# A change to a kernel

A Trainium2 kernel in raw Bass. Each change is traced through the code before it is run; then its result is given, and at the end why.

## The inputs

From the reference program:

~~~python
kernel_name = 'mk_conv_attn_hybrid_d2_conv_nchw512_r4_6087c5'
~~~

The reference program's inputs, by name, type and shape:

~~~text
x: float32 [32, 128, 32, 32]
L0_conv_gn_w: float32 [128]
L0_conv_gn_b: float32 [128]
L0_conv_qkv_w: float32 [384, 128]
L0_conv_qkv_b: float32 [384]
L0_conv_proj_w: float32 [128, 128]
L0_conv_proj_b: float32 [128]
L1_attn_in_proj_w: float32 [384, 128]
L1_attn_in_proj_b: float32 [384]
L1_attn_out_w: float32 [128, 128]
L1_attn_out_b: float32 [128]
L1_attn_ln1_g: float32 [128]
L1_attn_ln1_b: float32 [128]
L1_attn_w1: float32 [512, 128]
L1_attn_b1: float32 [512]
L1_attn_w2: float32 [128, 512]
L1_attn_b2: float32 [128]
L1_attn_ln2_g: float32 [128]
L1_attn_ln2_b: float32 [128]
L1_ffn_kernel: float32 [128, 128]
L1_ffn_bias: float32 [128]
L1_ffn_input_scale: float32 [1]
L1_ffn_kernel_scale: float32 [1]
L1_ffn_output_grad_scale: float32 [1]
~~~

## The kernel

This version passes the check below. Parts that the changes do not touch are left out, as marked.

~~~python
from contextlib import ExitStack
import concourse.bass as bass
import numpy as np
from concourse import mybir
F32 = mybir.dt.float32
F16 = mybir.dt.float16
BF16 = mybir.dt.bfloat16
I32 = mybir.dt.int32
ALU = mybir.AluOpType
ACT = mybir.ActivationFunctionType
X = mybir.AxisListType.X
IMAGES, C, N = 32, 128, 1024
P = 128
HALF = 512
HT = HALF // P
MT = N // P
GROUP = C // 32
HEADS, HD, WIN = 8, 16, 32
FF = 4 * C
FT = FF // P
# ... lines 21 to 65 stand in the diff
LAYER_USES = ("turn_in", "q", "k", "v", "score0", "score1", "pv0", "out", "turn_mid", "up0", "up1",
              "up2", "up3", "down", "turn_q", "ffn")
RELEASE = {
    "qg": ("qg_lo", 2, False), "kg": ("kg_lo", 2, False), "vg": ("vg_lo", 2, False),
    "turn_x": ("xt_made", 2, False), "max": ("max_out", 2 * MT, False), "shift": ("shift_made", 2, False),
    "st": ("p_made", 2 * MT, False), "gn1": ("gn_mean", 1, False), "gn2": ("gn_veps", 1, False),
    "turn_in": ("x_lo", 1, True), "q": ("q_lo", 1, True), "k": ("k_lo", 1, True), "v": ("v_lo", 1, True),
    "score0": ("sub_made", 2, True), "score1": ("sub_made", 2, True), "pv0": ("o_lo", 1, True),
    "out": ("y1_made", 1, True), "turn_mid": ("m_lo", 1, True), "up0": ("hid_made", FT, True),
    "up1": ("hid_made", FT, True), "up2": ("hid_made", FT, True), "up3": ("hid_made", FT, True),
    "down": ("y2_made", 1, True), "turn_q": ("qt_made", 1, True), "ffn": ("o_made", 1, True),
# ... lines 77 to 95 stand in the diff
        for name, index, off in steps:
            if (name, index) in BANK:
                b, img = BANK[name, index], i + off
                if b in holder:
                    pname, pindex, pimg = holder[b]
# ... lines 101 to 112 stand in the diff
    with ctx:
        def sb(name, shape, dt=F32):
            return ctx.enter_context(nc.sbuf_tensor(name, shape, dt))
        def sem(name):
            return ctx.enter_context(nc.semaphore(name))
        QG, KG, VG, PROJ, Q, K, V, OUT, PVG = range(9)
        wh, wl = sb("wh", [P, 9, P], F16), sb("wl", [P, 9, P], BF16)
        w1h, w1l = sb("w1h", [P, FF], F16), sb("w1l", [P, FF], BF16)
        w2h, w2l = sb("w2h", [P, FT, P], F16), sb("w2l", [P, FT, P], BF16)
        kh, kl = sb("kh", [P, P], F16), sb("kl", [P, P], BF16)
        cols = sb("cols", [P, 26])
        (QGB, KGB, VGB, PROJB, GNW, GNB, QB, KB, VB, LN1B, FFNB, B1) = range(12)
        B1F, BFB, LN1G, S_IN, S_K, R_IN, R_K, S_BOTH = 15, 19, 20, 21, 22, 23, 24, 25
# ... lines 126 to 150 left out
        qgh, qgl = sb("qgh", [P, N], F16), sb("qgl", [P, N], F16)
        kgh, kgl = sb("kgh", [P, N], F16), sb("kgl", [P, N], F16)
        vgh, vgl = sb("vgh", [P, MT, PVW], F16), sb("vgl", [P, MT, P], F16)
        cm = sb("cm", [P, MT, 2])
# ... lines 155 to 157 left out
        shift = sb("shift", [P, 2, HT, P], BF16)
# ... lines 159 to 165 left out
        xh, xl = sb("xh", [P, 2, HALF], F16), sb("xl", [P, 2, HALF], F16)
# ... lines 167 to 189 left out
        def bank(name, index):
            return ps[:, BANK[name, index], :]
        def tiles(ap):
            return ap.rearrange("p (a b) -> p a b", b=P)
        s = {n: sem(n) for n in """weights_in const_made const_mask setup_dve setup_mm
            x_in gn_stats gn_mv gn_mm gn_mean gn_diff gn_var gn_veps gn_pow gn_scale gn_neg gn_coef h32_made h_hi h_lo
            qg_mm kg_mm vg_mm turn_x_mm qg_hi kg_hi vg_hi qg_lo kg_lo vg_lo xt_made
            max_mm max_out cmax_made chi_made cparts_made shift_turned shift_made
            st_mm p_made p_hi0 p_hi1 p_lo pv_mm rsum_made t_made
            turn_in_mm turn_mid_mm x_hi x_lo q_mm k_mm v_mm
            q_hi q_lo k_hi k_lo v_hi v_lo score_mm smax_made sub_made exp_made ssum_made srec_made prob_made
            et_made pt_hi pt_lo pv_win_mm o_hi o_lo out_mm y1_made r1_made m_hi m_lo
            up_mm hid_made hid_hi hid_lo down_mm y2_made t2a_made t2b_made t2_made scaled clipped
            expo_made expo_low u_made rounded qz_made turn_q_mm qt_made ffn_mm o_made""".split()}
        s.update({n: sem(n) for h in range(2) for n in (f"keys_in{h}", f"probs_in{h}0", f"probs_in{h}1", f"stored{h}")})
        s.update({f"{n}{k}": sem(f"{n}{k}") for k in range(4) for n in ("ln_stats", "ln_mv", "ln_veps", "ln_pow", "ln_shift", "norm_made")})
        def upto(unit, k=1, per=1, step=1):
            return (unit * per + k) * step
        def due(value):
# ... lines 209 to 218 stand in the diff
            iteration("second", 1, True, True, True)
            with engine.Fori(2, images - 1) as i:
                iteration("steady", i, True, True, True)
            iteration("last", images - 1, True, True, False)
            iteration("tail", images, False, True, False)
        @block.sync
        def _(sp):
            def load(dst, src):
                sp.dma_start(dst, src).then_inc(s["weights_in"], 16)
            def prologue():
                sp.dma_start(x_sb[:, :], a["x"][0]).then_inc(s["x_in"], 16)
                load(wraw[:, QG:QG + 2, :].rearrange("p a b -> p (a b)"), a["qkv_w_t"][:, 0:2 * P])
                load(wraw[:, VG, :], a["v_w"])
# ... lines 232 to 237 left out
                with nc.allow_non_contiguous_dma("short vectors, once"):
                    for at, width, name in ((QGB, 3, "qkv_b"), (PROJB, 1, "proj_b"), (GNW, 1, "gn_w"), (GNB, 1, "gn_b"),
                                            (QB, 3, "in_b"), (LN1B, 1, "ln1_b"), (FFNB, 1, "ffn_b"), (B1, FT, "b1"),
                                            (LN1G, 1, "ln1_g")):
                        load(cols[:, at:at + width], a[name].rearrange("(t p) -> p t", p=P))
                    load(col(S_IN), a["s_in"].partition_broadcast(P))
                    load(col(S_K), a["s_k"].partition_broadcast(P))
                for at, name in ((BO, "out_b"), (RG1, "ln1_g"), (RB1, "ln1_b"), (RB2, "b2"), (RG2, "ln2_g"),
                                 (RBL2, "ln2_b"), (PROJR, "proj_b")):
                    load(rows[:, at, :], a[name].partition_broadcast(P))
            def place_keys(kind, img, h):
                sp.wait_ge(s["k_hi"], upto(2 * img + h))
                sp.wait_ge(s["k_lo"], upto(2 * img + h))
                for head in range(HEADS):
                    mine = slice(HD * head, HD * (head + 1))
                    sp.dma_start(kbd[mine, h, head, :, :], kk[mine, h, :, :]).then_inc(s[f"keys_in{h}"], 16)
            def place_probs(pair):
                def step(kind, img, h):
                    sp.wait_ge(s["pt_hi"], upto(2 * img + h, pair + 1, per=2))
                    sp.wait_ge(s["pt_lo"], upto(2 * img + h, pair + 1, per=2))
                    for w in range(4):
                        mine = slice(WIN * w, WIN * (w + 1))
                        for part in range(2):
# ... lines 261 to 267 stand in the diff
        def _(pool):
            g = nc.gpsimd
            def prologue():
                for tile, value in ((identf, 0.0), (identh, 0.0), (sel, 0.0), (group_mean, 1.0 / GROUP), (halfpow, -0.5)):
                    g.memset(tile[:], value).then_inc(s["const_made"], 1)
                pool.wait_ge(s["const_made"], 5)
                for tile in (identf, identh):
                    g.affine_select(out=tile[:], in_=tile[:], compare_op=ALU.not_equal, fill=1.0, base=0,
                                    pattern=[[-1, P]], channel_multiplier=1).then_inc(s["const_mask"], 1)
                gm = group_mean[:].rearrange("p (a b) -> p a b", b=GROUP)
                g.affine_select(out=gm, in_=gm, compare_op=ALU.is_ge, fill=0.0, base=0,
                                pattern=[[-GROUP, P // GROUP], [0, GROUP]], channel_multiplier=1).then_inc(s["const_mask"], 1)
# ... lines 280 to 286 left out
                for tile, value in ((cparts[:], 0.0), (minus1[:], -1.0), (vgh[:], 1.0), (ones, 1.0), (ones16[:], 1.0), (shift[:], 0.0)):
                    g.memset(tile, value).then_inc(s["const_made"], 1)
                gn2(None, 0, 0)
                for tile in (vh, vl, kbd, ptbd):
                    g.memset(tile[:], 0.0).then_inc(s["const_made"], 1)
            def gn2(kind, img, _):
# ... lines 293 to 298 left out
                g.tensor_tensor(hl[:], h32[:], hh[:], ALU.subtract).then_inc(s["h_lo"], 1)
            def st(kind, img, c):
                pool.wait_ge(s[f"p_hi{c % 2}"], upto(img, c // 2 + 1, per=MT))
                if due(value := upto(img, c + 1 - PRING, per=2 * MT)):
# ... lines 303 to 313 left out
            def power_step(k):
                def step(kind, img, h):
                    power(2 * img + h, k, h)
                return step
            def place_lo(pair):
                def step(kind, img, h):
                    n = 2 * img + h
                    pool.wait_ge(s["pt_hi"], upto(n, pair + 1, per=2))
                    if due(value := upto(img - 1, 8, per=8, step=16)):
                        pool.wait_ge(s[f"probs_in{h}{pair}"], value)
                    g.tensor_tensor(pt[:, h, pair, 1, :], et[:, h, :], pt[:, h, pair, 0, :],
                                    ALU.subtract).then_inc(s["pt_lo"], 1)
                return step
            def norm_mid(kind, img, h):
# ... lines 328 to 331 left out
                def step(kind, img, h):
                    n = 2 * img + h
                    pool.wait_ge(s["hid_hi"], upto(n, f + 1, per=FT))
                    if due(value := upto(n - 1)):
                        pool.wait_ge(s["down_mm"], value)
                    g.tensor_tensor(fl[:, f, :], hid[:, f % 2, :], fh[:, f, :], ALU.subtract).then_inc(s["hid_lo"], 1)
                return step
            def norm_out(kind, img, h):
                n = 2 * img + h
                g.tensor_tensor(t[:, h], t[:, h], row(RBL2), ALU.add).then_inc(s["t2b_made"], 1)
                pool.wait_ge(s["norm_made2"], upto(n))
                g.tensor_tensor(y[:, h], y[:, h], row(RG2), ALU.mult).then_inc(s["t2a_made"], 1)
# ... lines 344 to 350 stand in the diff
        @block.scalar
        def _(act):
            sc = nc.scalar
            def prologue():
                gn2(None, 0, 0)
            def gn2(kind, img, _):
                act.wait_ge(s["gn_coef"], upto(img))
                act.wait_ge(s["x_in"], upto(img, step=16))
                if due(value := upto(img - 1, 2, per=2)):
                    act.wait_ge(s["vg_mm"], value)
                sc.activation(hh[:], x_sb[:], ACT.Identity, bias=gt(GBIAS), scale=gt(GSCALE)).then_inc(s["h_hi"], 1)
            def load_x(kind, img, _):
# ... lines 363 to 369 left out
            def normalise(dst, src, k):
                def step(kind, img, h):
                    act.wait_ge(s[f"ln_shift{k}"], upto(2 * img + h))
                    for j in range(HT):
                        last = sc.activation(dst[:, h, P * j:P * (j + 1)] if dst is z else dst[:, h, j, :], src[:, h, j, :],
                                             ACT.Identity, bias=nshift[:, h, j:j + 1], scale=rstd[:, h, j:j + 1])
                    last.then_inc(s[f"norm_made{k}"], 1)
                return step
            def global_hi(name, dst, bias):
                def step(kind, img, c):
                    act.wait_ge(s[name + "_mm"], upto(img, c + 1, per=2))
                    sc.activation(dst[:, HALF * c:HALF * (c + 1)], bank(name, c), ACT.Identity,
                                  bias=col(bias)).then_inc(s[name + "_hi"], 1)
# ... lines 383 to 389 stand in the diff
                act.wait_ge(s["st_mm"], upto(img, c + 1, per=2 * MT))
                if due(value := upto(img, c + 1 - PRING, per=2 * MT)):
                    act.wait_ge(s["p_lo"], value)
                sc.activation(p32[:, c % PRING, :], bank("st", c), ACT.Exp, scale=C ** -0.5).then_inc(s["p_made"], 1)
                if c % 2 == 0:
                    act.wait_ge(s["p_made"], upto(img, c + 1, per=2 * MT))
                    if due(value := upto(img, c + 1 - PRING, per=2 * MT)):
                        act.wait_ge(s["pv_mm"], value)
                    sc.activation(ph[:, c % PRING, :], p32[:, c % PRING, :], ACT.Copy).then_inc(s["p_hi0"], 1)
            def turned_hi(name, signal):
                def step(kind, img, h):
                    n = 2 * img + h
                    act.wait_ge(s[name + "_mm"], upto(n))
                    sc.activation(xh[:, h, :], bank(name, h), ACT.Copy).then_inc(s[signal], 1)
                return step
            def q(kind, img, h):
                act.wait_ge(s["q_mm"], upto(2 * img + h))
                sc.activation(qh[:, h, :], bank("q", h), ACT.Identity, bias=col(QB)).then_inc(s["q_hi"], 1)
            def k(kind, img, h):
                n = 2 * img + h
                act.wait_ge(s["k_mm"], upto(n))
                if due(value := upto(img - 1, HEADS, per=HEADS, step=16)):
                    act.wait_ge(s[f"keys_in{h}"], value)
                sc.activation(kk[:, h, 0, :], bank("k", h), ACT.Identity, bias=col(KB)).then_inc(s["k_hi"], 1)
# ... lines 414 to 420 stand in the diff
                    mine = slice(HD * odd, HD * (odd + 1))
                    dst = vh[:, h, odd].rearrange("p a (b c) -> p (a b) c", c=2 * HD)
                    last = sc.activation(dst[:, :, mine], src[:, :, mine], ACT.Copy)
                last.then_inc(s["v_hi"], 1)
            def score(pair):
                def step(kind, img, h):
                    act.wait_ge(s["sub_made"], upto(2 * img + h, pair + 1, per=2))
                    sc.activation(e[:, h, :], e[:, h, :], ACT.Exp, scale=HD ** -0.5).then_inc(s["exp_made"], 1)
                return step
            def place_hi(pair):
                def step(kind, img, h):
                    n = 2 * img + h
# ... lines 433 to 437 left out
            def pv1(kind, img, h):
                act.wait_ge(s["pv_win_mm"], upto(2 * img + h))
                sc.activation(oh[:, h, :], bank("pv0", h), ACT.Copy).then_inc(s["o_hi"], 1)
# ... lines 441 to 448 left out
                    if due(value := upto(n - 1)):
                        act.wait_ge(s["down_mm"], value)
                    sc.activation(fh[:, f, :], hid[:, f % 2, :], ACT.Copy).then_inc(s["hid_hi"], 1)
                return step
            def turn_q(kind, img, h):
                act.wait_ge(s["turn_q_mm"], upto(2 * img + h))
                sc.activation(qt[:, h, :], bank("turn_q", h)[:, 0:HALF // 2].bitcast(BF16), ACT.Copy).then_inc(s["qt_made"], 1)
            def ffn(kind, img, h):
                n = 2 * img + h
                act.wait_ge(s["ffn_mm"], upto(n))
                if due(value := upto(img - 1, step=16)):
                    act.wait_ge(s[f"stored{h}"], value)
# ... lines 461 to 467 stand in the diff
                      "turn_mid": turned_hi("turn_mid", "m_hi"), "up0": up(0), "up1": up(1), "up2": up(2),
                      "up3": up(3), "turn_q": turn_q, "ffn": ffn}, prologue)
        @block.vector
        def _(dve):
            v_ = nc.vector
            setup = [0]
            def link(ins):
                setup[0] += 1
                ins.then_inc(s["setup_dve"], 1)
                dve.wait_ge(s["setup_dve"], setup[0])
            def prologue():
                gn0(None, 0, 0)
# ... lines 480 to 484 left out
                gn1(None, 0, 0)
                gn2(None, 0, 0)
                dve.wait_ge(s["setup_mm"], 1)
                for w in (QG, KG, Q, K, V, OUT):
# ... lines 489 to 521 left out
            def gn0(kind, img, _):
# ... lines 523 to 528 left out
            def gn1(kind, img, _):
                dve.wait_ge(s["gn_mm"], upto(img, 1, per=2))
                v_.tensor_copy(gt(GMEAN), bank("gn1", 0)[:, 0:1]).then_inc(s["gn_mean"], 1)
# ... lines 532 to 535 left out
            def gn2(kind, img, _):
                dve.wait_ge(s["gn_mm"], upto(img, 2, per=2))
                v_.tensor_scalar(gt(GEPS), bank("gn2", 0)[:, 0:1], EPS, None, ALU.add).then_inc(s["gn_veps"], 1)
# ... lines 539 to 545 left out
                if due(value := upto(img - 1)):
                    dve.wait_ge(s["h_lo"], value)
                v_.tensor_scalar(h32[:], x_sb[:], gt(GSCALE), gt(GBIAS), ALU.mult, ALU.add).then_inc(s["h32_made"], 1)
            def global_lo(name, hi, lo, bias):
                def step(kind, img, c):
                    dve.wait_ge(s[name + "_hi"], upto(img, c + 1, per=2))
                    part = slice(HALF * c, HALF * (c + 1))
                    v_.scalar_tensor_tensor(lo[:, part], bank(name, c), col(bias), hi[:, part], ALU.add,
                                            ALU.subtract).then_inc(s[name + "_lo"], 1)
                return step
            def vg(kind, img, c):
                dve.wait_ge(s["vg_hi"], upto(img, c + 1, per=2))
                part = slice(HT * c, HT * (c + 1))
                v_.tensor_tensor(vgl[:, part, :], tiles(bank("vg", c)), vgh[:, part, 0:C], ALU.subtract).then_inc(s["vg_lo"], 1)
            def turn_x(kind, img, c):
                dve.wait_ge(s["turn_x_mm"], upto(img, c + 1, per=2))
                v_.tensor_tensor(xt[:, c], tiles(bank("turn_x", c)), row(PROJR), ALU.add).then_inc(s["xt_made"], 1)
# ... lines 563 to 569 stand in the diff
                v_.tensor_copy(chi[:], cmax[:]).then_inc(s["chi_made"], 1)
                dve.wait_ge(s["chi_made"], upto(img, c + 1, per=2))
                if due(value := upto(img, c, per=2)):
# ... lines 573 to 578 stand in the diff
            def st(kind, img, c):
                if c % 2 == 0:
                    return
                dve.wait_ge(s["p_made"], upto(img, c + 1, per=2 * MT))
                if due(value := upto(img, c + 1 - PRING, per=2 * MT)):
                    dve.wait_ge(s["pv_mm"], value)
                v_.tensor_copy(ph[:, c % PRING, :], p32[:, c % PRING, :]).then_inc(s["p_hi1"], 1)
            def pv(kind, img, c):
                if c % MT != MT - 1:
                    return
                h = c // MT
                dve.wait_ge(s["pv_mm"], upto(img, c + 1, per=2 * MT))
                acc = ps[:, PV_BANKS[0]:PV_BANKS[1] + 1, 0:2 * PVW].rearrange("p a (b c) -> p a b c", c=PVW)
# ... lines 592 to 596 left out
                for j in range(HT):
                    last = v_.scalar_tensor_tensor(t[:, h, j, :], acc[:, j // 2, j % 2, 0:C], rsum[:, j // 2, j % 2:j % 2 + 1],
# ... lines 599 to 612 left out
            def ln_in(kind, img, h):
# ... lines 614 to 631 left out
            def v(kind, img, h):
                dve.wait_ge(s["v_hi"], upto(2 * img + h))
                src = bank("v", h).rearrange("p (b c) -> p b c", c=2 * HD)
                for odd in range(2):
# ... lines 636 to 638 left out
                    last = v_.tensor_tensor(lo[:, :, mine], src[:, :, mine], hi[:, :, mine], ALU.subtract)
# ... lines 640 to 668 left out
            def pv1(kind, img, h):
                dve.wait_ge(s["o_hi"], upto(2 * img + h))
                v_.tensor_tensor(ol[:, h, :], bank("pv0", h), oh[:, h, :], ALU.subtract).then_inc(s["o_lo"], 1)
# ... lines 672 to 677 left out
            def down(kind, img, h):
# ... lines 679 to 681 left out
                v_.tensor_tensor(y[:, h], tiles(bank("down", h)), res[:, h], ALU.add).then_inc(s["y2_made"], 1)
                dve.wait_ge(s["y2_made"], upto(n))
                variance(y, n, 2, h)
            def ln_q(kind, img, h):
                dve.wait_ge(s["t2_made"], upto(2 * img + h))
                variance(t, 2 * img + h, 3, h)
            def quant(kind, img, h):
                n = 2 * img + h
                dve.wait_ge(s["norm_made3"], upto(n))
                v_.tensor_scalar(z[:, h], z[:, h], E4M3_MAX, -E4M3_MAX, ALU.min, ALU.max).then_inc(s["clipped"], 1)
                dve.wait_ge(s["clipped"], upto(n))
                v_.tensor_scalar(expo[:].bitcast(I32), z[:, h].bitcast(I32), EXP_MASK, None, ALU.bitwise_and).then_inc(s["expo_made"], 1)
                dve.wait_ge(s["expo_made"], upto(n))
                v_.tensor_scalar(expo[:], expo[:], E4M3_MIN_NORMAL, None, ALU.max).then_inc(s["expo_low"], 1)
                dve.wait_ge(s["expo_low"], upto(n))
                v_.scalar_tensor_tensor(z[:, h], expo[:], ROUND_3_BITS, z[:, h], ALU.mult, ALU.add).then_inc(s["rounded"], 1)
# ... lines 698 to 706 stand in the diff
                      "quant": quant}, prologue)
        @block.tensor
        def _(pe):
            mm = nc.tensor.matmul
            def claim(kind, img, name, index):
                if (kind, name, index) not in before:
                    return
                pname, pindex, back = before[kind, name, index]
                signal, per, by_half = RELEASE[pname]
                if by_half:
                    k = int(pname[-1]) + 1 if per > 1 else 1
                    pe.wait_ge(s[signal], upto(2 * (img - back) + pindex, k, per=per))
                else:
# ... lines 720 to 722 left out
            def three(dst, lhi, llo, rhi, rlo, first=True, last=True, **kw):
                mm(dst, lhi, rhi, start=first, stop=False, **kw)
                mm(dst, lhi, rlo, start=False, stop=False, **kw)
                return mm(dst, llo, rhi, start=False, stop=last, **kw)
            def prologue():
                gn1(None, 0, 0)
# ... lines 729 to 736 left out
                gn2(None, 0, 0)
                pe.wait_ge(s["setup_dve"], SETUP_STEPS)
            def gn1(kind, img, _):
                claim(kind or "prologue", img, "gn1", 0)
# ... lines 741 to 743 left out
                mm(bank("gn1", 0)[:, 0:1], group_mean[:], gmv[:, 0:1], start=True, stop=True).then_inc(s["gn_mm"], 1)
            def gn2(kind, img, _):
                claim(kind or "prologue", img, "gn2", 0)
                pe.wait_ge(s["gn_var"], upto(img))
                mm(bank("gn2", 0)[:, 0:1], group_mean[:], gt(GVAR), start=True, stop=True).then_inc(s["gn_mm"], 1)
            def project(name, w):
                def step(kind, img, c):
                    claim(kind, img, name, c)
                    pe.wait_ge(s["h_hi"], upto(img))
                    pe.wait_ge(s["h_lo"], upto(img))
                    part = slice(HALF * c, HALF * (c + 1))
                    three(bank(name, c), wh[:, w, :], wl[:, w, :], hh[:, part], hl[:, part]).then_inc(s[name + "_mm"], 1)
# ... lines 756 to 761 stand in the diff
                last.then_inc(s["vg_mm"], 1)
            def turn_x(kind, img, c):
                claim(kind, img, "turn_x", c)
                for j in range(HT):
                    part = slice(HALF * c + P * j, HALF * c + P * (j + 1))
                    last = nc.tensor.transpose(bank("turn_x", c)[:, P * j:P * (j + 1)], x_sb[:, part], identf[:])
                last.then_inc(s["turn_x_mm"], 1)
            def row_max(kind, img, c):
                claim(kind, img, "max", c)
                pe.wait_ge(s["qg_hi"], upto(img, c // MT + 1, per=2))
                pe.wait_ge(s["kg_hi"], upto(img, c % 2 + 1, per=2))
                mm(bank("max", c), qgh[:, P * (c // 2):P * (c // 2 + 1)], kgh[:, HALF * (c % 2):HALF * (c % 2 + 1)],
                   start=True, stop=True).then_inc(s["max_mm"], 1)
            def turn_shift(kind, img, c):
                claim(kind, img, "shift", c)
                pe.wait_ge(s["cparts_made"], upto(img, c + 1, per=2))
                nc.tensor.transpose(bank("shift", c)[:, 0:P], cparts[:], identf[:]).then_inc(s["shift_turned"], 1)
            def st(kind, img, c):
                h, j = divmod(c, MT)
                claim(kind, img, "st", c)
# ... lines 782 to 785 left out
                mm(bank("st", c), minus1[:], shift[:, h].rearrange("p a b -> p (a b)"), start=True, stop=False)
                three(bank("st", c), kgh[:, keys], kgl[:, keys], qgh[:, queries], qgl[:, queries],
                      first=False).then_inc(s["st_mm"], 1)
            def pv(kind, img, c):
                h, j = divmod(c, MT)
# ... lines 791 to 794 left out
                pe.wait_ge(s[f"p_hi{c % 2}"], upto(img, c // 2 + 1, per=MT))
                pe.wait_ge(s["p_lo"], upto(img, c + 1, per=2 * MT))
                for q in range(HT):
                    b, at = PV_BANKS[q // 2], PVW * (q % 2)
                    part = slice(P * q, P * (q + 1))
                    mm(ps[:, b, at:at + PVW], ph[:, c % PRING, part], vgh[:, j, :], start=j == 0 and q % 2 == 0,
                       stop=False, skip_group_check=True)
                    mm(ps[:, b, at:at + C], ph[:, c % PRING, part], vgl[:, j, :], start=False, stop=False,
                       skip_group_check=True)
                    last = mm(ps[:, b, at:at + PVW], pl[:, c % PRING, part], vgh[:, j, :], start=False,
                              stop=j == MT - 1, skip_group_check=True)
                last.then_inc(s["pv_mm"], 1)
            def turn(name, src, k):
                def step(kind, img, h):
                    n = 2 * img + h
                    claim(kind, img, name, h)
                    pe.wait_ge(s[f"norm_made{k}"], upto(n))
                    for j in range(HT):
                        last = nc.tensor.transpose(bank(name, h)[:, P * j:P * (j + 1)], src[:, h, j, :], identf[:])
# ... lines 814 to 828 stand in the diff
                last.then_inc(s["v_mm"], 1)
            def score(pair):
                def step(kind, img, h):
                    n = 2 * img + h
                    name = f"score{pair}"
                    claim(kind, img, name, h)
                    pe.wait_ge(s["q_lo"], upto(n))
                    pe.wait_ge(s[f"keys_in{h}"], upto(img, HEADS, per=HEADS, step=16))
                    for tt in range(2):
                        for m, (left, part) in enumerate(((qh, 0), (qh, 1), (ql, 0))):
                            for w in range(4):
                                tok = P * (2 * pair + tt) + WIN * w
# ... lines 841 to 845 left out
            def pv_win(pair):
                def step(kind, img, h):
                    n = 2 * img + h
                    if pair == 0:
                        claim(kind, img, "pv0", h)
                        pe.wait_ge(s["v_lo"], upto(n))
                    pe.wait_ge(s[f"probs_in{h}{pair}"], upto(img, 8, per=8, step=16))
                    for j in (2 * pair, 2 * pair + 1):
                        for m, (val, part, odd) in enumerate(((vh, 0, 0), (vl, 0, 0), (vh, 1, 0), (vh, 0, 1), (vl, 0, 1), (vh, 1, 1))):
                            for two in range(4):
                                head = 2 * two + odd
                                last = mm(ps[WIN * two:WIN * (two + 1), BANK["pv0", h], P * j:P * (j + 1)],
# ... lines 858 to 863 left out
            def out_proj(kind, img, h):
# ... lines 865 to 867 left out
                for j in range(HT):
                    part = slice(P * j, P * (j + 1))
                    last = three(bank("out", h)[:, part], oh[:, h, part], ol[:, h, part], wh[:, OUT, :], wl[:, OUT, :],
                                 first=False, last=j == HT - 1)
# ... lines 872 to 879 left out
            def down(kind, img, h):
                n = 2 * img + h
                claim(kind, img, "down", h)
                bias_first(bank("down", h), BIAS_DOWN)
                pe.wait_ge(s["hid_lo"], upto(n, FT, per=FT))
                for j in range(HT):
                    part = slice(P * j, P * (j + 1))
                    for f in range(FT):
                        last = three(bank("down", h)[:, part], fh[:, f, part], fl[:, f, part], w2h[:, f, :], w2l[:, f, :],
                                     first=False, last=f == FT - 1 and j == HT - 1)
                last.then_inc(s["down_mm"], 1)
            def turn_q(kind, img, h):
                claim(kind, img, "turn_q", h)
                pe.wait_ge(s["qz_made"], upto(2 * img + h))
                dst = bank("turn_q", h)[:, 0:HALF // 2].bitcast(BF16)
                for j in range(HT):
                    last = nc.tensor.transpose(dst[:, P * j:P * (j + 1)], qz[:, h, j, :], identh[:])
                last.then_inc(s["turn_q_mm"], 1)
            def ffn(kind, img, h):
                n = 2 * img + h
                claim(kind, img, "ffn", h)
                pe.wait_ge(s["qt_made"], upto(n))
                for j in range(HT):
                    part = slice(P * j, P * (j + 1))
                    dst = bank("ffn", h)[:, part]
                    mm(dst, t[:, h, j, :], identf[:], is_transpose=True, start=True, stop=False)
# ... lines 906 to 912 stand in the diff
                     "up3": up(3), "down": down, "turn_q": turn_q, "ffn": ffn}, prologue)
SETUP_STEPS = 2 + 12 + 6 + 2 * 10 + 1 + 4 + 2 + 3 + 1 + 5 + 1 + 2
def kernel(**inputs):
    import concourse.bacc as _bacc
    from concourse.bass_utils import run_bass_kernel_spmd as _run
    def arr(name):
        return np.ascontiguousarray(inputs[name])
    qkv_w = arr("L0_conv_qkv_w")
    arrays = {
        "x": arr("x").reshape(IMAGES, C, N),
        "qkv_w_t": np.ascontiguousarray(qkv_w.T), "v_w": np.ascontiguousarray(qkv_w[2 * C:]),
        "proj_w_t": np.ascontiguousarray(arr("L0_conv_proj_w").T),
# ... lines 925 to 934 left out
    aps = {n: nc.dram_tensor("in_" + n, v.shape, F32, kind="ExternalInput").ap() for n, v in arrays.items()}
    out = nc.dram_tensor("out_y", (IMAGES, C, N), F32, kind="ExternalOutput").ap()
    build(nc, aps, out)
    r = _run(nc, [{"in_" + n: v for n, v in arrays.items()}], core_ids=[0])
    return r.results[0]["out_y"].reshape(IMAGES, C, 32, 32)
~~~

## The check

Each version is built for the chip and then run in the instruction-level simulator with its race detector on. The run must end, and the outputs must be finite and agree with the reference within bounds. A version can fail by a data race, a semaphore race, a deadlock, NaN or inf, wrong values, a read of memory that it has not written, or a refusal by the build. The simulator fills memory that was never written with NaN and refuses most reads of bytes that still belong to an earlier tile.

## Change 1, to the kernel above

~~~diff
--- before.py
+++ after.py
@@ -21,45 +21,42 @@
 PVW = C + 1
 SLOTS = 24
 FIRST_ST = 8
-PV_LAG = 2
 PRING = 4
 EPS = 1e-5
 E4M3_MAX = 448.0
 EXP_MASK = 0x7F800000
 E4M3_MIN_NORMAL = 2.0 ** -6
 ROUND_3_BITS = 1.5 * 2.0 ** 20
-STEPS = [("ln_in", 0), ("norm_in", 1), ("turn_in", 2), ("q", 3), ("k", 3), ("v", 4), ("score0", 5),
-         ("prob0", 6), ("score1", 6), ("place0", 7), ("prob1", 7), ("place1", 8), ("pv0", 10), ("pv1", 11),
-         ("out", 12), ("norm_mid", 13), ("turn_mid", 14), ("up0", 15), ("up1", 15), ("up2", 16), ("up3", 16),
-         ("down", 17), ("norm_out", 18), ("ln_q", 19), ("quant", 20), ("turn_q", 21), ("ffn", 22)]
-def schedule():
-    slots = [[] for _ in range(SLOTS)]
-    def put(slot, name, index):
-        slots[slot % SLOTS].append((name, index, slot // SLOTS))
-    for c in range(2):
-        put(0, "qg", c)
-        put(0, "kg", c)
-        put(3, "turn_x", c)
-        put(2, "vg", c)
-    for c in range(2 * MT):
-        put(FIRST_ST + c, "st", c)
-        put(FIRST_ST + c + PV_LAG, "pv", c)
-    chunk = 0
-    for slot, count in zip(range(1, 8), (1, 2, 2, 3, 3, 3, 2)):
-        for _ in range(count):
-            put(slot, "max", chunk)
-            chunk += 1
-            if chunk in (MT, 2 * MT):
-                put(slot + (chunk == MT), "shift", chunk // MT - 1)
+TIMES = {
+    "qg": (0.0, 1.0), "kg": (0.1, 1.1), "vg": (2.2, 2.6), "turn_x": (3.3, 4.3),
+    "max": tuple(2.0 + 0.65 * c for c in range(MT)) + tuple(8.3 + 0.9 * c for c in range(MT)),
+    "maxima": (7.1, 15.2), "shift": (7.5, 15.7), "st": tuple(8.0 + c for c in range(2 * MT)),
+    "load_x": 14.5, "gn0": 17.5, "gn1": 18.5, "gn2": 20.5,
+}
+PV_AFTER = 2.2
+LAYER_TIMES = {
+    "ln_in": 0.3, "norm_in": 1.2, "turn_in": 2.4, "k": 3.5, "q": 4.1, "v": 4.5, "score0": 5.6, "prob0": 6.4,
+    "score1": 6.5, "place0": 7.3, "prob1": 7.4, "place1": 8.3, "pv0": 10.3, "pv1": 11.3, "out": 12.4,
+    "norm_mid": 13.3, "turn_mid": 14.3, "up0": 15.4, "up1": 15.5, "up2": 16.4, "up3": 16.5, "down": 18.1,
+    "norm_out": 18.9, "ln_q": 19.7, "quant": 20.3, "turn_q": 21.3, "ffn": 22.1,
+}
+LATER = {"pe": 0.0, "act": 0.1, "dve": 0.2, "pool": 0.3, "sp": 0.3}
+LATER_STEP = {}
+def order(engine):
+    found = []
+    def put(name, index, at):
+        at += LATER[engine] + LATER_STEP.get((engine, name), 0.0)
+        found.append((at % SLOTS, name, index, int(at // SLOTS)))
+    for name, times in TIMES.items():
+        for index, at in enumerate(times if isinstance(times, tuple) else (times,)):
+            put(name, index, at)
+            if name == "st":
+                put("pv", index, at + PV_AFTER)
     for h in range(2):
-        for name, offset in STEPS:
-            put(FIRST_ST + MT * (h + 1) + PV_LAG - 1 + offset, name, h)
-    put(14, "load_x", 0)
-    put(17, "gn0", 0)
-    put(18, "gn1", 0)
-    put(20, "gn2", 0)
-    return slots
-SCHEDULE = schedule()
+        for name, at in LAYER_TIMES.items():
+            put(name, h, FIRST_ST + MT * (h + 1) + 1 + at)
+    return [(name, index, lag) for _, name, index, lag in sorted(found, key=lambda x: x[0])]
+ORDER = {engine: order(engine) for engine in LATER}
 NEXT = ("load_x", "gn0", "gn1", "gn2")
 GLOBAL_BANKS, LAYER_BANKS, PV_BANKS = (0, 1, 2), (3, 4, 5), (6, 7)
 GLOBAL_USES = ("qg", "kg", "vg", "turn_x", "max", "shift", "st", "gn1", "gn2")
@@ -77,19 +74,17 @@
 }
 def bank_table():
     bank, turn = {}, {GLOBAL_USES: 0, LAYER_USES: 0}
-    for slot in SCHEDULE:
-        for name, index, _ in slot:
-            for uses, banks in ((GLOBAL_USES, GLOBAL_BANKS), (LAYER_USES, LAYER_BANKS)):
-                if name in uses:
-                    bank[name, index] = banks[turn[uses] % 3]
-                    turn[uses] += 1
+    for name, index, _ in ORDER["pe"]:
+        for uses, banks in ((GLOBAL_USES, GLOBAL_BANKS), (LAYER_USES, LAYER_BANKS)):
+            if name in uses:
+                bank[name, index] = banks[turn[uses] % 3]
+                turn[uses] += 1
     return bank
 BANK = bank_table()
-def steps_of(new, old, nxt):
-    for slot in SCHEDULE:
-        for name, index, lag in slot:
-            if (name in NEXT and nxt) or (name not in NEXT and (old if lag else new)):
-                yield name, index, -1 if lag else 1 if name in NEXT else 0
+def steps_of(engine, new, old, nxt):
+    for name, index, lag in ORDER[engine]:
+        if (name in NEXT and nxt) or (name not in NEXT and (old if lag else new)):
+            yield name, index, -lag if name not in NEXT else 1
 def tenants(images):
     holder, table = {}, {}
     def iteration(kind, i, steps):
@@ -101,12 +96,12 @@
                     table[kind, name, index] = (pname, pindex, img - pimg)
                 holder[b] = (name, index, img)
     iteration("prologue", -1, [("gn1", 0, 1), ("gn2", 0, 1)])
-    iteration("first", 0, steps_of(True, False, True))
-    iteration("second", 1, steps_of(True, True, True))
+    iteration("first", 0, steps_of("pe", True, False, True))
+    iteration("second", 1, steps_of("pe", True, True, True))
     for i in range(2, images - 1):
-        iteration("steady", i, steps_of(True, True, True))
-    iteration("last", images - 1, steps_of(True, True, False))
-    iteration("tail", images, steps_of(False, True, False))
+        iteration("steady", i, steps_of("pe", True, True, True))
+    iteration("last", images - 1, steps_of("pe", True, True, False))
+    iteration("tail", images, steps_of("pe", False, True, False))
     return table
 def build(nc, a, out, images=IMAGES):
     ctx = ExitStack()
@@ -209,10 +204,10 @@
             return not isinstance(value, int) or value > 0
         before = tenants(images)
         block = ctx.enter_context(nc.Block())
-        def run(engine, table, prologue):
+        def run(engine, key, table, prologue):
             prologue()
             def iteration(kind, i, new, old, nxt):
-                for name, index, off in steps_of(new, old, nxt):
+                for name, index, off in steps_of(key, new, old, nxt):
                     if name in table:
                         table[name](kind, i + off, index)
             iteration("first", 0, True, False, True)
@@ -261,7 +256,7 @@
                             sp.dma_start(ptbd[mine, h, part, 2 * pair:2 * pair + 2, w, :],
                                          pt[mine, h, pair, part, :].rearrange("p (a b) -> p a b", a=2)).then_inc(s[f"probs_in{h}{pair}"], 16)
                 return step
-            run(sp, {"k": place_keys, "place0": place_probs(0), "place1": place_probs(1)}, prologue)
+            run(sp, "sp", {"k": place_keys, "place0": place_probs(0), "place1": place_probs(1)}, prologue)
             for h in range(2):
                 sp.wait_ge(s[f"stored{h}"], 16 * images)
         @block.gpsimd
@@ -344,7 +339,7 @@
                 pool.wait_ge(s["t2a_made"], upto(n))
                 pool.wait_ge(s["t2b_made"], upto(n))
                 g.tensor_tensor(t[:, h], t[:, h], y[:, h], ALU.add).then_inc(s["t2_made"], 1)
-            run(pool, {"gn2": gn2, "st": st, "ln_in": power_step(0), "place0": place_lo(0),
+            run(pool, "pool", {"gn2": gn2, "st": st, "ln_in": power_step(0), "place0": place_lo(0),
                        "place1": place_lo(1), "out": power_step(1), "norm_mid": norm_mid, "up0": up(0), "up1": up(1),
                        "up2": up(2), "up3": up(3), "down": power_step(2), "norm_out": norm_out,
                        "ln_q": power_step(3)}, prologue)
@@ -383,7 +378,7 @@
                 return step
             def vg(kind, img, c):
                 act.wait_ge(s["vg_mm"], upto(img, c + 1, per=2))
-                if kind == "first" and c == 0:
+                if isinstance(img, int) and img == 0 and c == 0:
                     act.wait_ge(s["const_made"], 11)
                 sc.activation(vgh[:, HT * c:HT * (c + 1), 0:C], tiles(bank("vg", c)), ACT.Copy).then_inc(s["vg_hi"], 1)
             def st(kind, img, c):
@@ -414,7 +409,7 @@
             def v(kind, img, h):
                 n = 2 * img + h
                 act.wait_ge(s["v_mm"], upto(n))
-                if kind == "first":
+                if isinstance(img, int) and img == 0:
                     act.wait_ge(s["const_made"], 15)
                 src = bank("v", h).rearrange("p (b c) -> p b c", c=2 * HD)
                 for odd in range(2):
@@ -461,7 +456,7 @@
                 sc.activation(o_sb[:, h, :], bank("ffn", h), ACT.Identity, bias=col(BFB)).then_inc(s["o_made"], 1)
                 act.wait_ge(s["o_made"], upto(n))
                 act.dma_start(out[img, :, HALF * h:HALF * (h + 1)], o_sb[:, h, :]).then_inc(s[f"stored{h}"], 16)
-            run(act, {"norm_in": normalise(y, t, 0), "norm_mid": normalise(y, y, 1), "norm_out": normalise(y, y, 2),
+            run(act, "act", {"norm_in": normalise(y, t, 0), "norm_mid": normalise(y, y, 1), "norm_out": normalise(y, y, 2),
                       "quant": normalise(z, t, 3), "load_x": load_x, "gn2": gn2, "qg": global_hi("qg", qgh, QGB), "kg": global_hi("kg", kgh, KGB), "vg": vg, "st": st,
                       "turn_in": turned_hi("turn_in", "x_hi"), "q": q, "k": k, "v": v, "score0": score(0),
                       "score1": score(1), "place0": place_hi(0), "place1": place_hi(1), "pv1": pv1,
@@ -563,7 +558,7 @@
             def row_max(kind, img, c):
                 dve.wait_ge(s["max_mm"], upto(img, c + 1, per=2 * MT))
                 v_.reduce_max(cm[:, c // 2, c % 2:c % 2 + 1], bank("max", c), X).then_inc(s["max_out"], 1)
-            def make_shift(kind, img, c):
+            def maxima(kind, img, c):
                 dve.wait_ge(s["max_out"], upto(img, MT * (c + 1), per=2 * MT))
                 v_.reduce_max(cmax[:], cm[:, HT * c:HT * (c + 1), :], X).then_inc(s["cmax_made"], 1)
                 dve.wait_ge(s["cmax_made"], upto(img, c + 1, per=2))
@@ -573,6 +568,7 @@
                     dve.wait_ge(s["shift_turned"], value)
                 v_.tensor_copy(cparts[:, 0:HT], chi[:])
                 v_.tensor_tensor(cparts[:, HT:2 * HT], cmax[:], chi[:], ALU.subtract).then_inc(s["cparts_made"], 1)
+            def make_shift(kind, img, c):
                 dve.wait_ge(s["shift_turned"], upto(img, c + 1, per=2))
                 turned = ps[0:2 * HT, BANK["shift", c]:BANK["shift", c] + 1, 0:P].to_broadcast([2 * HT, HT, P])
                 v_.tensor_tensor(shift[0:2 * HT, c], turned, sel[:], ALU.mult).then_inc(s["shift_made"], 1)
@@ -698,9 +694,9 @@
                 dve.wait_ge(s["rounded"], upto(n))
                 v_.scalar_tensor_tensor(qz[:, h].rearrange("p a b -> p (a b)"), expo[:], -ROUND_3_BITS, z[:, h], ALU.mult,
                                         ALU.add).then_inc(s["qz_made"], 1)
-            run(dve, {"gn0": gn0, "gn1": gn1, "gn2": gn2, "qg": global_lo("qg", qgh, qgl, QGB),
+            run(dve, "dve", {"gn0": gn0, "gn1": gn1, "gn2": gn2, "qg": global_lo("qg", qgh, qgl, QGB),
                       "kg": global_lo("kg", kgh, kgl, KGB), "vg": vg, "turn_x": turn_x, "max": row_max,
-                      "shift": make_shift, "st": st, "pv": pv, "ln_in": ln_in,
+                      "maxima": maxima, "shift": make_shift, "st": st, "pv": pv, "ln_in": ln_in,
                       "turn_in": turned_lo("turn_in", "x_hi", "x_lo"), "q": q, "k": k, "v": v, "score0": score(0),
                       "score1": score(1), "prob0": prob(0), "prob1": prob(1), "pv1": pv1, "out": out_proj,
                       "turn_mid": turned_lo("turn_mid", "m_hi", "m_lo"), "down": down, "ln_q": ln_q,
@@ -756,6 +752,7 @@
                 return step
             def vg(kind, img, c):
                 claim(kind, img, "vg", c)
+                pe.wait_ge(s["h_lo"], upto(img))
                 for j in range(HT):
                     part = slice(HALF * c + P * j, HALF * c + P * (j + 1))
                     last = three(bank("vg", c)[:, P * j:P * (j + 1)], hh[:, part], hl[:, part], wh[:, PVG, :], wl[:, PVG, :])
@@ -814,15 +811,16 @@
                     last.then_inc(s[name + "_mm"], 1)
                 return step
             def q(kind, img, h):
-                n = 2 * img + h
                 claim(kind, img, "q", h)
-                pe.wait_ge(s["x_lo"], upto(n))
+                pe.wait_ge(s["x_lo"], upto(2 * img + h))
                 three(bank("q", h), wh[:, Q, :], wl[:, Q, :], xh[:, h, :], xl[:, h, :]).then_inc(s["q_mm"], 1)
             def k(kind, img, h):
                 claim(kind, img, "k", h)
+                pe.wait_ge(s["x_lo"], upto(2 * img + h))
                 three(bank("k", h), wh[:, K, :], wl[:, K, :], xh[:, h, :], xl[:, h, :]).then_inc(s["k_mm"], 1)
             def v(kind, img, h):
                 claim(kind, img, "v", h)
+                pe.wait_ge(s["x_lo"], upto(2 * img + h))
                 for j in range(HT):
                     part = slice(P * j, P * (j + 1))
                     last = three(bank("v", h)[:, part], xh[:, h, part], xl[:, h, part], wh[:, V, :], wl[:, V, :])
@@ -906,7 +904,7 @@
                     mm(dst, kh[:], qt[:, h, part], start=False, stop=False)
                     last = mm(dst, kl[:], qt[:, h, part], start=False, stop=True)
                 last.then_inc(s["ffn_mm"], 1)
-            run(pe, {"gn1": gn1, "gn2": gn2, "qg": project("qg", QG), "kg": project("kg", KG), "vg": vg, "turn_x": turn_x,
+            run(pe, "pe", {"gn1": gn1, "gn2": gn2, "qg": project("qg", QG), "kg": project("kg", KG), "vg": vg, "turn_x": turn_x,
                      "max": row_max, "shift": turn_shift, "st": st, "pv": pv, "turn_in": turn("turn_in", y, 0), "q": q,
                      "k": k, "v": v, "score0": score(0), "score1": score(1), "pv0": pv_win(0), "pv1": pv_win(1),
                      "out": out_proj, "turn_mid": turn("turn_mid", y, 1), "up0": up(0), "up1": up(1), "up2": up(2),
~~~

### Trace

1. Hunks in order.
- `PV_LAG`, `STEPS` and `schedule()` become `TIMES`, `LAYER_TIMES`, `LATER` and a sorted `ORDER` per engine.
- `bank_table` and `tenants` use the PE order; `steps_of` takes an engine.
- `run` takes an engine key, and all five calls pass one.
- ACT `vg` and `v` test `img == 0` in place of `kind == "first"` for `const_made`.
- `make_shift` splits into `maxima` (cm, cmax, chi, cparts) and `make_shift` (shift).
- PE `vg` gains an `h_lo` wait; `k` and `v` gain `x_lo` waits; `k` now precedes `q`.

2. Could one step get different lags on different engines? That needs a time within 0.3 below 24 or 48. Half 0 starts at 17, so `at` would lie in 6.7 to 7.0; the neighbours are 6.5 and 7.3. Half 1 starts at 25, so 22.7 to 23.0; its last is 22.1, reaching 47.4 at +0.3. `pv` 13 is 23.2, at most 23.5, and `pv` 14 is 24.2. `st` 15 ends at 23.3. Every lag is 0 or 1 and agrees across engines, so `-lag` serves first, second, steady, last and tail alike.

3. Global banks, three in rotation, 44 uses. PE order: qg0 0.0, kg0 0.1, qg1 1.0, kg1 1.1, max0 2.0, vg0 2.2, vg1 2.6, max1 2.65, then turn_x0 and max2 at 3.3. Does a claim ever wait for something later?
- kg1 waits qg0 (`qg_lo`, DVE 0.2); max0 waits kg0 (0.3); vg0 waits qg1 (1.2); vg1 waits kg1 (1.3); max1 waits max0 (2.2).
- Middle: shift0 7.5, st0 8.0, max8 8.3, st1 9.0. st1 waits shift0 (DVE 7.7); max9 at 9.2 waits st0 (`p_made`, 8.1).
- Wrap: 44 mod 3 is 2, so qg0 at 24.0 takes bank 0 after st14 (ACT 22.1), and kg0 takes bank 1 after st15 (23.1).
`tenants` follows the real holder, so the irregular wrap is counted.

4. Layer banks, 32 uses over both halves. From the top: pv0 h0 3.3 (bank 3), turn_in h1 3.4 (4), k h1 4.5 (5), q h1 5.1 (3), out h0 5.4 (4), v h1 5.5 (5).
- q h1 waits `o_lo` of pv0 h0, from DVE `pv1` at 4.5; PE `pv_win(1)` at 4.3 is already issued. That is the tightest claim.
- Later: up0 h0 8.4 waits score0 h1 (6.8), up2 9.4 waits score1 h1 (7.7), ffn h0 15.1 waits pv0 h1 (12.5), q h0 21.1 waits down h1 (19.3), turn_q h1 22.3 waits k h0 (20.7), score1 h0 23.5 waits turn_q h1 (22.4).
- Wrap: pv0 h0 27.3 waits ffn h1 (23.2), turn_in h1 27.4 waits score1 h0 (23.7), k h1 28.5 waits score0 h0 (22.8).
All owners release earlier in the order.

5. Some waits run against the times. ACT `score` waits `sub_made`, whose step sits at DVE +0.2 against ACT +0.1; ACT `gn2` waits `gn_coef` from DVE likewise. A cycle needs a DVE step queued ahead that waits on an ACT step queued behind. DVE steps wait on the same-named ACT step 0.1 earlier, or on an ACT step further back (`prob` on `score`), so only a tie ordered differently on the two queues can do it.

6. The dangerous tie is `gn2` 20.5 with `k` half 0, 17 + 3.5 = 20.5. If ACT had gn2 then k while DVE had k then gn2, DVE k would wait `k_hi` behind an ACT gn2 that waits for DVE: deadlock. Both values are exactly 20.5, and the same offset is added to each, so keys stay equal. `sorted` is stable and `TIMES` is put first: gn2 precedes k on every engine. The cycle cannot form.
Score1 h1 ties with shift0 at 7.5, but ACT has no shift, and neither PE step depends on the other. turn_x0 with max2, and max11 with st3, are independent in either order.

7. Pool's powers are steps at +0.3 that follow DVE's variance steps; `variance` is left out. Pool steps queued ahead of a power depend on counterparts that precede that DVE step. `place1` h0 ties with `ln_in` h1 at 1.3; its Pool step needs ACT at 1.4, which needs DVE prob1 at 0.6, ahead of ln_in at 1.5. No loop arises.

8. Does the split of `make_shift` lose an order? DVE row_max 7 is at 6.75, `maxima` 0 at 7.3, PE shift 7.5, `make_shift` 7.7. Second half: row_max 15 at 14.8, maxima 15.4, PE 15.7, DVE 15.9, st8 at 16.0. `maxima` still waits `shift_turned` for c before rewriting cparts, so the PE has read the old copy. cmax and chi are rewritten only after make_shift 0 passed `shift_turned`, which follows `cparts_made`. `shift[:, c]` is rewritten after a PE transpose that follows the previous image's st steps, and the Trainium skill says matmuls complete in program order. The wait inside PE `st` is in left-out lines.

9. Does k before q read xh or xl early? `k` now has `pe.wait_ge(s["x_lo"], ...)`, and x_lo follows x_hi through `turned_lo`. Score still waits `q_lo` and `keys_in`. kk's rewrite has its `keys_in` wait; the kbd copies follow `k_mm`, behind the previous image's score on the PE. That closes.

10. Other buffers. pv 15 of the old image runs at 1.2, before vg0 at 2.2, so ACT's write of vgh after `vg_mm` follows those reads. qgh and kgh are rewritten after `qg_mm` and `kg_mm`, past st15 at 23. xt is read by DVE pv at 1.4 before turn_x writes at 3.5. t is rewritten after pv_mm at 17.2 and 25.2, both past ffn of that half at 15.1 and 23.1. On DVE prob0 (23.6) still precedes score1 (23.7), so e is consumed first. prob1's wait before overwriting et is left out; Pool place0 needs only ACT place0, so waiting for it makes no cycle.

11. Rings and constants. ACT `st` c for even c, and DVE `st` c for odd c, wait pv c-4, at PE c + 6.2, before c + 8.1. DVE pv 7 is 17.4 and ln_in 17.5; pv 15 and ln_in h1 are 25.4 and 25.5. ACT `v` h1 of image 0 runs in "second" with an integer img, so it waits 15 as h0 does; the vgh count of 11 is 5 + 6. PE `vg` waits `h_lo`, which follows `h_hi`.

12. No fault is found. The riskiest access is ACT gn2 beside k at 20.5, closed by `sorted(found, key=lambda x: x[0])` being stable over equal keys; the tightest bank reuse is q h1 over pv0 h0, closed by `claim` on `o_lo`. What remains open is left-out waits. The forecast is a pass.

Verdict before the run: it passes the check (chance of passing: 86 in 100).

### Result

The version passed the check.

## Why change 1 passed

A near version failed with a data race:

~~~text
RaceCondition: Single-core race (core 0)
WRITE(xh) without proper synchronization with prior op READ(xh) which is PE instruction #262, but this WRITE is only synchronized with PE instructions through #244.
Prior Instruction I-4191 :  PE Matmult out=[dt.float32@ps_set+2048:[[4096, 128], [1, 512]]] in=[dt.float16@xh_set:[[1024, 128], [1, 512]], dt.float16@wh_set+640:[[1152, 128], [1, 128]]] start_tensor_calc=True stop_tensor_calc=False tile_size=(128, 128) tile_position=(0, 0) 
[cut]
~~~

From that version to this one (the hunks that bear on the fault; 6 others are left out):

~~~diff
--- before.py
+++ after.py
@@ -811,13 +812,14 @@
                 return step
             def q(kind, img, h):
-                n = 2 * img + h
                 claim(kind, img, "q", h)
-                pe.wait_ge(s["x_lo"], upto(n))
+                pe.wait_ge(s["x_lo"], upto(2 * img + h))
                 three(bank("q", h), wh[:, Q, :], wl[:, Q, :], xh[:, h, :], xl[:, h, :]).then_inc(s["q_mm"], 1)
             def k(kind, img, h):
                 claim(kind, img, "k", h)
+                pe.wait_ge(s["x_lo"], upto(2 * img + h))
                 three(bank("k", h), wh[:, K, :], wl[:, K, :], xh[:, h, :], xl[:, h, :]).then_inc(s["k_mm"], 1)
             def v(kind, img, h):
                 claim(kind, img, "v", h)
+                pe.wait_ge(s["x_lo"], upto(2 * img + h))
                 for j in range(HT):
                     part = slice(P * j, P * (j + 1))
~~~

The easiest break is the new order of `k` and `q`. `LAYER_TIMES` puts `k` at 3.5 and `q` at 4.1, so `k` is now the first PE reader of `xh` after `turn_in`. If only `q` waits on `x_lo`, nothing holds `k` back.

The near version had that hole. Its message names a matmul reading `xh_set` at offset 0 with `wh_set+640`: 640 / 128 = 5, which is `K`, half 0. `ps_set+2048` is bank 4, `k` half 0's bank in the rotation. The unordered writer is likely ACT's `turned_hi` for `turn_in`, which waits only on `turn_in_mm`. In the first iteration the PE issues, between the last `turn_in` transpose and `k`, `st` 12 (4 matmuls), `pv` 10 (12) and `gn2` (1): 244 + 17 + 1 = 262, which fits the ids.

Here `k` has its own `pe.wait_ge(s["x_lo"], upto(2 * img + h))`. DVE's `x_lo` follows ACT's `x_hi` through `turned_lo` (its arguments are printed, its body is left out), so the write comes first and the read after. `v` gained the same wait, though PE order after `k` would already cover it. Before the change, `q` preceded `k` and its wait covered both. The rule, a write must be ordered with every earlier read, comes from the message; the missing order from the code.

The trace in hindsight. The forecast was right. Step 9 decided it: it asked whether `k` before `q` reads `xh` early and closed it on the new `x_lo` wait.

No step that the verdict rests on is false, but these two side remarks are. Step 12 calls `q` h1 over `pv0` h0 the tightest bank reuse, with a gap of 5.1 - 4.5 = 0.6; by step 3's own times `max` 1 over `max` 0 is tighter, at 2.65 - 2.2 = 0.45. Step 10 says that Pool `place0` needs only ACT `place0`; `place_lo` also waits on `probs_in` of the previous image, which is earlier work and makes no cycle.

Recounted and correct: 44 global and 32 layer uses, the wrap of `qg` 0 and `kg` 0 onto `st` 14 and `st` 15, every layer claim in step 4, and the exact tie at 20.5.

Step 12 ranked the `gn2` tie above the `xh` read, which the near run shows was the live hazard. Steps 7 to 11 lean partly on left-out lines: `variance`, the wait in PE `st`, the body of `turned_lo`, the `et` wait, and the Pool wait before `hl`. The pass settles those for the simulator; the chip was not run.

To carry over. When steps on one engine are reordered, find which step now reads each shared buffer first, and check that this step itself, or a step ahead of it on that engine, carries the wait the old first reader supplied for those behind it.
